# A change to a kernel

A Trainium2 kernel in raw Bass. Each change is traced through the code before it is run; then its result is given, and at the end why.

## The inputs

The reference program's inputs, by name, type and shape:

~~~text
L0_attn_x: float32 [4, 256, 256]
L0_attn_Wq: float32 [256, 256]
L0_attn_Wkv_down: float32 [64, 256]
L0_attn_Wk_up: float32 [256, 64]
L0_attn_Wv_up: float32 [256, 64]
L0_attn_Wo: float32 [256, 256]
L0_ffn_w_fc: float32 [1024, 256]
L0_ffn_w_proj: float32 [256, 1024]
~~~

## The kernel

This version passes the check below. Parts that the changes do not touch are left out, as marked.

~~~python
import concourse.bass as bass
from concourse import mybir
from contextlib import ExitStack
B, T, C, L, H, F = 4, 256, 256, 64, 16, 1024
HD = C // H
P = 128
WINDOW, SINK = 64, 4
TT_ = T // P
CC = C // P
FC = F // P
G = 4
NT = H // G
BLK = 64
VW = HD + 1
QB = 128.0
LN_EPS, FFN_EPS = 1e-5, 1e-6
BIAS_ROWS = BLK + 2 * H + SINK
MASKED = -(2.0 ** 100)
NORM = 2.0 ** 8
KV_SCALE = 2.0 ** -6
LEAST = 2.0 ** -32
def layer_kernel(nc, x, wq, wkv, wku, wvu, wo, wfc, wproj, c_idf, c_idh, c_idb, c_mask0, c_mask1,
                 c_msink, c_bias, c_mov, c_rowlo, c_gmask, c_vsmask, c_vsones, out):
    fp32 = mybir.dt.float32
    bf16, fp16 = mybir.dt.bfloat16, mybir.dt.float16
    ALU = mybir.AluOpType
    ACT = mybir.ActivationFunctionType
    AX = mybir.AxisListType
    ctx = ExitStack()
    with ctx:
        def sb(name, shape, dt):
            return ctx.enter_context(nc.sbuf_tensor(name, shape, dt))
        def sem(name):
            return ctx.enter_context(nc.semaphore(name))
        idf = sb("idf", [P, P], fp32)
# ... lines 36 to 43 left out
        gmask = sb("gmask", [P, G], fp32)
        vsmask = sb("vsmask", [H * SINK, H], fp32)
        ones = sb("ones", [P, P], fp32)
        neghalf = sb("neghalf", [P, 5], fp32)
        wq_r = sb("wq_r", [P, CC, C], fp32)
        wkv_r = sb("wkv_r", [L, C], fp32)
        wku_r = sb("wku_r", [P, CC, L], fp32)
        wvu_r = sb("wvu_r", [P, CC, L], fp32)
        wo_r = sb("wo_r", [P, CC, C], fp32)
        wfc_r = sb("wfc_r", [P, FC, C], fp32)
        wpr_r = sb("wpr_r", [P, CC, F], fp32)
        wqT = sb("wqT", [P, 2, CC, H, 2, HD], fp16)
        wkvT = sb("wkvT", [P, 2, CC, L], fp16)
        wkT = sb("wkT", [L, 2, H, 2, HD], fp16)
        wvT = sb("wvT", [L, 2, C], fp16)
        woT = sb("woT", [P, 2, CC, C], fp16)
        neg_t = sb("neg_t", [P, 2, FC * C], fp16)
        tern = sb("tern", [P, 2, FC * C], fp16)
        fcT = sb("fcT", [P, CC, F], fp16)
        prT = sb("prT", [P, FC, C], fp16)
        wsum = sb("wsum", [P, 2, FC], fp32)
# ... lines 65 to 68 left out
        wsq = sb("wsq", [P, 5, 2], fp32)
        junk = sb("junk", [P, 5, CC * C], bf16)
# ... lines 71 to 73 left out
        sc = sb("sc", [P, 5], fp32)
# ... lines 75 to 92 left out
        a1 = sb("a1", [P, TT_], fp32)
        txs = sb("txs", [P, TT_, C], fp32)
        xhT = sb("xhT", [P, CC, T], fp16)
        xlT = sb("xlT", [P, CC, T], fp16)
        thT = sb("thT", [P, CC, T], fp16)
        tlT = sb("tlT", [P, CC, T], fp16)
        latH = sb("latH", [L, T], fp16)
        latL = sb("latL", [L, T], fp16)
        latSH = sb("latSH", [L, H, SINK], fp16)
        latSL = sb("latSL", [L, H, SINK], fp16)
        qh = sb("qh", [P, NT * T], fp16)
        Q = sb("Q", [P, NT, T], fp16)
        KH = sb("KH", [P, NT, T], fp16)
        KL = sb("KL", [P, NT, T], fp16)
        BDH = sb("BDH", [P, NT, P], fp16)
        BDL = sb("BDL", [P, NT, P], fp16)
        VH = sb("VH", [P, 3, H, VW], fp16)
        VL = sb("VL", [P, 3, H, VW], fp16)
        vs32 = sb("vs32", [H * SINK, H, HD], fp32)
        VSH = sb("VSH", [H * SINK, H, VW], fp16)
        VSL = sb("VSL", [H * SINK, H, VW], fp16)
# ... lines 114 to 118 left out
        EH = sb("EH", [P, G, NT, T], fp16)
        EL = sb("EL", [P, G, NT, T], fp16)
        ES32 = sb("ES32", [H * SINK, T], fp32)
        ESH = sb("ESH", [H * SINK, T], fp16)
        ESL = sb("ESL", [H * SINK, T], fp16)
# ... lines 124 to 142 left out
        a2 = sb("a2", [P, TT_], fp32)
        t2h = sb("t2h", [P, TT_, FC, P], fp16)
        t2l = sb("t2l", [P, TT_, FC, P], fp16)
        ring = [ctx.enter_context(nc.psum_tensor(f"ring{i}", [P, 2, 512], fp32)) for i in range(3)]
        aux = ctx.enter_context(nc.psum_tensor("aux", [P, 512], fp32))
        acc = ctx.enter_context(nc.psum_tensor("acc", [P, 512], fp32))
        ps_wq, ps_wku, ps_wvu = ring[0][:, 0, :], ring[0][0:L, 1, 0:C], ring[0][0:L, 1, C:2 * C]
        ps_wkv, ps_wo = ring[1][:, 0, 0:CC * L], ring[1][:, 1, :]
        def stage(name, per):
            return sem(name), per, 0
        primed = []
        def primed_stage(name, per):
            primed.append(sem(name))
            return primed[-1], per, 1
        ld_id = sem("ld_id"); ld_const = sem("ld_const"); ld_wf = sem("ld_wf"); ld_wp = sem("ld_wp")
        ld_w = [sem(f"ld_w{n}") for n in ("q", "kv", "ku", "vu", "o")]
        ld_x = stage("ld_x", 16); ld_res = stage("ld_res", 16); st_out = primed_stage("st_out", 16)
        memsets = sem("memsets")
        N_SET = 8
        N_CONST = 16 * 11
# ... lines 163 to 170 left out
        lath_ok = stage("lath_ok", 2); latl_ok = stage("latl_ok", 2); qh_ok = stage("qh_ok", 1); q_ok = stage("q_ok", 1)
# ... lines 172 to 185 left out
        DF, DB = 7, 10
        dve_f = stage("dve_f", DF); dve_b = stage("dve_b", DB)
        def wait(eng, st, b, k=None):
            s, per, start = st
            v = b * per + (per if k is None else k) + start
            if not isinstance(v, int) or v > start:
                eng.wait_ge(s, v)
        def wait_before(eng, st, b):
            wait(eng, st, b, 0)
        def wait_apart(eng, st, b, k=None):
            wait(eng, st, b, k)
            if not isinstance(b, int):
                eng.sem_inc(passed, 1)
        x_v = x.rearrange("b (i p) c -> b p i c", p=P)
        out_v = out.rearrange("b (i p) c -> b p i c", p=P)
        USES = (
# ... lines 202 to 209 left out
        NU = len(USES)
        assert NU % 3 == 0
        AT = {(n, i): u for u, (n, i, _) in enumerate(USES)}
        def take(eng, name, i, b, back, front):
            u = AT[(name, i)]
            v, cur = u, True
            while True:
# ... lines 217 to 229 left out
                for st, k in USES[v][2]:
                    if cur:
                        wait(eng, st, b + 1 if is_front else b, k)
                    elif is_front:
                        wait(eng, st, b, k)
# ... lines 235 to 238 left out
        def hidden_slot(i, front):
            return ring[AT[("t2T", i)] % 3] if front else ring[AT[("p2", 1 + i)] % 3]
        def ffn_bank(front):
            return acc if front else ring[AT[("p2", 3)] % 3][:, 0, :]
        def schedule(eng, body):
            body(-2, False, False, True)
            body(-1, False, True, True)
            with eng.Fori(0, B - 2) as b:
                body(b, True, True, True)
            body(B - 2, True, True, False)
            body(B - 1, True, False, False)
        block = ctx.enter_context(nc.Block())
        @block.sync
        def _(sp):
            sp.dma_start(idf[:], c_idf).then_inc(ld_id, 16)
            sp.dma_start(xin[:], x_v[0]).then_inc(ld_x[0], 16)
            sp.dma_start(wku_r[:], wku.rearrange("(c p) k -> p c k", p=P)).then_inc(ld_w[2], 16)
            sp.dma_start(wo_r[:], wo.rearrange("(c p) k -> p c k", p=P)).then_inc(ld_w[4], 16)
            sp.dma_start(wfc_r[:], wfc.rearrange("(c p) k -> p c k", p=P)).then_inc(ld_wf, 16)
            sp.dma_start(wpr_r[:], wproj.rearrange("(c p) k -> p c k", p=P)).then_inc(ld_wp, 16)
            for dst, src in ((rowlo, c_rowlo), (gmask, c_gmask), (vsmask, c_vsmask), (idh, c_idh), (VSH, c_vsones),
                             (idb, c_idb), (mask0, c_mask0), (mask1, c_mask1), (msink, c_msink), (mov, c_mov),
                             (bias, c_bias)):
                view = dst[:].bitcast(mybir.dt.uint16) if dst.dtype == bf16 else dst[:]
                sp.dma_start(view, src).then_inc(ld_const, 16)
            def body(b, back, front, rows):
                if back:
                    wait_before(sp, xa_ok, b)
                    sp.dma_start(xres[:], x_v[b]).then_inc(ld_res[0], 16)
                    wait(sp, o_ok, b)
                    sp.dma_start(out_v[b], ob[:]).then_inc(st_out[0], 16)
            schedule(sp, body)
            wait(sp, st_out, B - 1)
        @block.gpsimd
        def _(pool):
            for n, (dst, v) in enumerate(((neghalf, -0.5), (wsq, 0.0), (ones, 1.0), (BDH, 0.0), (BDL, 0.0),
                                          (VH, 1.0), (VL, 0.0), (VSL, 0.0))):
                nc.gpsimd.memset(dst[:], v).then_inc(memsets, 1)
            pool.wait_ge(memsets, N_SET)
            for s in primed:
                pool.sem_inc(s, 1)
            def norms():
                pool.wait_ge(bounds, 1)
                nc.gpsimd.tensor_tensor(rsq[:], sq[:], neghalf[:], ALU.pow).then_inc(pool_pro, 1)
                pool.wait_ge(pool_pro, 1)
                nc.gpsimd.tensor_tensor(root[:], sq[:], rsq[:], ALU.mult).then_inc(roots, 1)
            def low_half(b, r):
                gp, tp = divmod(r, 2)
                wait(pool, ex, b, r + 1)
                wait(pool, exh, b, r + 1)
                if r == 0:
                    wait_before(pool, pv, b)
                at = (slice(None), slice(2 * gp, 2 * gp + 2), slice(2 * tp, 2 * tp + 2))
                nc.gpsimd.tensor_tensor(EL[at].rearrange("p g t q -> p g (t q)"), E32[:, r],
                                        EH[at].rearrange("p g t q -> p g (t q)"), ALU.subtract).then_inc(el_ok[0], 1)
            def body(b, back, front, rows):
# ... lines 295 to 341 left out
                if front:
                    if back:
                        wait(pool, pv, b)
                    wait_apart(pool, vs_ok, f, 1)
                    nc.gpsimd.tensor_copy(VSH[:, :, 0:HD], vs32[:]).then_inc(vs_ok[0], 1)
                    wait(pool, vs_ok, f, 2)
                    nc.gpsimd.tensor_tensor(VSL[:, :, 0:HD], vs32[:], VSH[:, :, 0:HD], ALU.subtract).then_inc(vs_ok[0], 1)
                if back:
                    wait(pool, ffn_ok, b)
# ... lines 351 to 356 left out
                    nc.gpsimd.tensor_tensor(ob[:], att[:], xff[:], ALU.add).then_inc(o_ok[0], 1)
            schedule(pool, body)
        @block.scalar
        def _(act):
            act.dma_start(wq_r[:], wq.rearrange("(c p) k -> p c k", p=P)).then_inc(ld_w[0], 16)
            act.dma_start(wkv_r[:], wkv).then_inc(ld_w[1], 16)
            act.dma_start(wvu_r[:], wvu.rearrange("(c p) k -> p c k", p=P)).then_inc(ld_w[3], 16)
            for n, w in enumerate((wq_r, wkv_r, wku_r, wvu_r, wo_r)):
                act.wait_ge(ld_w[n], 16)
                if n == 0:
                    act.wait_ge(memsets, N_SET)
                rows = w.shape[0]
                flat = w[:].rearrange("p a k -> p (a k)") if len(w.shape) == 3 else w[:]
                nc.scalar.activation(junk[0:rows, n, 0:flat.shape[1]], flat, ACT.Square, accum_out=wsq[0:rows, n, 0:1]).then_inc(w_sq, 1)
            wait(act, xn_ok, 0)
            act.dma_start(xin[:], x_v[1]).then_inc(ld_x[0], 16)
            act.wait_ge(scales, 1)
            act.wait_ge(w_tr, 2)
            nc.scalar.activation(wkvT[:, 0], ps_wkv.rearrange("p (c l) -> p c l", c=CC), ACT.Copy, scale=sc[:, 1:2]).then_inc(w_ev, 1)
            for c in range(CC):
                nc.scalar.activation(wqT[:, 0, c, :, :, :], ps_wq[:, c * C:(c + 1) * C].rearrange("p (h e) -> p h e", h=H).unsqueeze(2).to_broadcast([P, H, 2, HD]),
                                     ACT.Copy, scale=sc[:, 0:1]).then_inc(w_ev, 1)
            act.wait_ge(w_tr, 3)
            nc.scalar.activation(woT[:, 0], ps_wo.rearrange("p (c k) -> p c k", c=CC), ACT.Copy, scale=sc[:, 4:5]).then_inc(w_ev, 1)
            def up_weights():
                nc.scalar.activation(wkT[:, 0], ps_wku.rearrange("p (h e) -> p h e", h=H).unsqueeze(2).to_broadcast([L, H, 2, HD]),
                                     ACT.Copy, scale=sc[0:L, 2:3]).then_inc(w_ev, 1)
                nc.scalar.activation(wvT[:, 0], ps_wvu, ACT.Copy, scale=sc[0:L, 3:4]).then_inc(w_ev, 1)
            def body(b, back, front, rows):
                f = b + 1
                def exponentials(r):
                    gp, tp = divmod(r, 2)
                    at = (slice(None), slice(2 * gp, 2 * gp + 2), slice(2 * tp, 2 * tp + 2))
                    src = ring[AT[("p2", r)] % 3]
                    wait(act, s2, b, r + 1)
                    if r == 0:
                        wait_before(act, el_ok, b)
                    nc.scalar.activation(E32[:, r], src[:], ACT.Exp, scale=un[:, 0:1]).then_inc(ex[0], 1)
                    nc.scalar.activation(EH[at].rearrange("p g t q -> p g (t q)"), src[:], ACT.Exp, scale=un[:, 0:1]).then_inc(exh[0], 1)
                if back and rows:
                    wait(act, xn_ok, b + 1)
                    act.dma_start(xin[:], x_v[b + 2]).then_inc(ld_x[0], 16)
                if back:
                    for i in range(TT_):
# ... lines 401 to 404 left out
                        nc.scalar.activation(gl[:, i, :], ring[AT[("fc", i)] % 3][:].rearrange("p a n -> p (a n)"),
                                             ACT.Gelu, scale=a1[:, i:i + 1]).then_inc(gelu[0], 1)
                if front:
                    wait(act, tr_x, f)
                    src = ring[AT[("f_tr", 0)] % 3]
                    if back:
                        wait(act, mm_q, b)
                    nc.scalar.activation(xhT[:], src[:, 0, :].rearrange("p (c t) -> p c t", c=CC), ACT.Copy).then_inc(xh_ok[0], 1)
                    if back:
                        wait(act, fc, b)
                    nc.scalar.activation(thT[:], src[:, 1, :].rearrange("p (c t) -> p c t", c=CC), ACT.Copy).then_inc(th_ok[0], 1)
                    if not back:
                        up_weights()
                if back:
                    wait(act, s2s, b)
                    wait_before(act, pv, b)
                    for e in (ES32, ESH):
                        nc.scalar.activation(e[:], aux[0:H * SINK, 0:T], ACT.Exp, scale=un[0:H * SINK, 0:1]).then_inc(exs[0], 1)
                    for r in range(3):
                        exponentials(r)
                if front:
                    wait(act, mm_lat, f)
                    if back:
                        wait(act, mm_v, b)
                    nc.scalar.activation(latH[:], aux[0:L, 0:T], ACT.Copy).then_inc(lath_ok[0], 1)
                    nc.scalar.activation(latSH[:], aux[0:L, 0:SINK].unsqueeze(1).to_broadcast([L, H, SINK]),
                                         ACT.Copy).then_inc(lath_ok[0], 1)
                    if not back:
                        weights()
                if back:
                    exponentials(3)
                if front:
                    wait(act, mm_q, f)
                    if back:
                        wait(act, q_ok, b)
                    nc.scalar.activation(qh[:], ring[AT[("f_q", 0)] % 3][:].rearrange("p a n -> p (a n)"), ACT.Copy).then_inc(qh_ok[0], 1)
                    wait(act, mm_k, f)
                    if back:
                        wait(act, s2s, b)
                    nc.scalar.activation(KH[:].rearrange("p t n -> p (t n)"), ring[AT[("f_k", 0)] % 3][:].rearrange("p a n -> p (a n)"),
                                         ACT.Copy, scale=KV_SCALE).then_inc(kh_ok[0], 1)
                def hidden_high(i):
                    wait(act, tr_h, b, i + 1)
                    if i == 0:
                        wait_before(act, pr, b)
                    nc.scalar.activation(t2h[:, i].rearrange("p k n -> p (k n)"), hidden_slot(i, front)[:].rearrange("p a n -> p (a n)"),
                                         ACT.Copy).then_inc(t2h_ok[0], 1)
                if back:
                    hidden_high(0)
# ... lines 454 to 470 left out
                def transposed_high():
                    wait(act, tr_y, b)
                    wait_before(act, mm_wo, b)
                    nc.scalar.activation(yhT[:], aux[:].rearrange("p (c t) -> p c t", c=CC), ACT.Copy).then_inc(yh_ok[0], 1)
                def ffn_scaled(i):
                    wait(act, pr, b, i + 1)
                    wait(act, a2_ok, b, i + 1)
                    if i == 0:
                        wait_before(act, xa_ok, b)
                    nc.scalar.activation(ffn[:, i, :], ffn_bank(front)[:, i * C:(i + 1) * C], ACT.Copy, scale=a2[:, i:i + 1]).then_inc(ffn_ok[0], 1)
# ... lines 481 to 500 left out
            def weights():
                act.wait_ge(undo, 1)
                act.wait_ge(ld_wf, 16)
                for c in range(FC):
                    nc.scalar.activation(tern[:, 0, c * C:(c + 1) * C], wfc_r[:, c, :], ACT.Abs,
                                         accum_out=wsum[:, 0, c:c + 1]).then_inc(w_abs, 1)
            def weights_transposed():
                for c, src in enumerate((acc[:], aux[:])):
                    act.wait_ge(w_tr, 4 + c)
                    nc.scalar.activation(fcT[:, c, :], src.bitcast(fp16), ACT.Copy).then_inc(w_ev, 1)
                for j, src in enumerate((acc[:], aux[:])):
                    act.wait_ge(w_tr, 6 + j)
                    nc.scalar.activation(prT[:, 4 * j:4 * j + 4, :], src.bitcast(fp16).rearrange("p (k c) -> p k c", k=4),
                                         ACT.Copy).then_inc(w_ev, 1)
            schedule(act, body)
        @block.vector
        def _(dve):
            def flat(t):
                return t.rearrange("p a n -> p (a n)")
            pro = [0]
            def did_pro(ins):
                pro[0] += 1
                ins.then_inc(dve_pro, 1)
            def settle_pro():
                dve.wait_ge(dve_pro, pro[0])
            def squared_norms():
                dve.wait_ge(w_sqtot, 1)
                nc.vector.tensor_scalar(sq[:], acc[:, 0:10].rearrange("p (a c) -> p a c", a=5)[:, :, 0], LEAST, None, ALU.max).then_inc(bounds, 1)
            def scale_factors():
                dve.wait_ge(roots, 1)
                nc.vector.tensor_scalar(sc[:], rsq[:], NORM, None, ALU.mult).then_inc(scales, 1)
                did_pro(nc.vector.tensor_scalar(rr[:, 0:1], root[:, 0:1], root[:, 2:3], 1.0 / (NORM ** 2 * HD ** 0.5), ALU.mult, ALU.mult))
                did_pro(nc.vector.tensor_scalar(rr[:, 1:2], root[:, 4:5], root[:, 3:4], NORM ** -2, ALU.mult, ALU.mult))
                settle_pro()
                nc.vector.tensor_scalar(un[:], rr[:], root[:, 1:2], 1.0 / (NORM * KV_SCALE), ALU.mult, ALU.mult).then_inc(undo, 1)
            def weight_low_halves(up):
                def low(ev, k, lo, src, hi):
                    dve.wait_ge(w_ev, ev)
                    nc.vector.scalar_tensor_tensor(out=lo, in0=src, scalar=sc[0:src.shape[0], k:k + 1], in1=hi,
                                                   op0=ALU.mult, op1=ALU.subtract).then_inc(w_lo, 1)
                if not up:
                    low(1, 1, wkvT[:, 1], ps_wkv.rearrange("p (c l) -> p c l", c=CC), wkvT[:, 0])
                    for c in range(CC):
                        for d in range(2):
                            low(3, 0, wqT[:, 1, c, :, d, :], ps_wq[:, c * C:(c + 1) * C].rearrange("p (h e) -> p h e", h=H), wqT[:, 0, c, :, d, :])
                else:
                    low(4, 4, woT[:, 1], ps_wo.rearrange("p (c k) -> p c k", c=CC), woT[:, 0])
                    for d in range(2):
                        low(6, 2, wkT[:, 1, :, d, :], ps_wku.rearrange("p (h e) -> p h e", h=H), wkT[:, 0, :, d, :])
                    low(6, 3, wvT[:, 1], ps_wvu, wvT[:, 0])
            def weights():
                dve.wait_ge(w_tot, 1)
                did_pro(nc.vector.tensor_reduce(out=gam[:], in_=acc[:, 0:2 * FC].rearrange("p (a c) -> p a c", a=2), axis=AX.X, op=ALU.add))
                settle_pro()
                nc.vector.tensor_scalar(gam128[:], gam[:], 1.0 / (F * C * QB), None, ALU.mult).then_inc(means, 1)
                did_pro(nc.vector.tensor_scalar(thr[:], gam[:], 1.0 / (F * C), FFN_EPS, ALU.mult, ALU.add))
                settle_pro()
                nc.vector.tensor_scalar(nthr[:], thr[:], -0.5, None, ALU.mult).then_inc(w_thr, 1)
                nc.vector.tensor_scalar(thr[:], thr[:], 0.5, None, ALU.mult).then_inc(w_thr, 1)
            def weight_sums():
                dve.wait_ge(ld_wp, 16)
                nc.vector.tensor_reduce(out=wsum[:, 1, :], in_=flat(wpr_r).rearrange("p (a k) -> p a k", k=C), axis=AX.X, op=ALU.add,
                                        apply_absolute_value=True).then_inc(w_abs, 1)
            def ternary(n):
                w = flat((wfc_r, wpr_r)[n])
                if n == 0:
                    did_pro(nc.vector.tensor_scalar(neg_t[:, n], w, nthr[:, n:n + 1], None, ALU.is_lt))
                    settle_pro()
                    dve.wait_ge(w_thr, 2)
                else:
                    dve.wait_ge(w_neg, 1)
                nc.vector.scalar_tensor_tensor(out=tern[:, n], in0=w, scalar=thr[:, n:n + 1], in1=neg_t[:, n],
                                               op0=ALU.is_gt, op1=ALU.subtract).then_inc(w_tern, 1)
            def body(b, back, front, rows):
                f = b + 1
                steps = {"f": 0, "b": 0}
                def did(ins, w):
                    steps[w] += 1
                    ins.then_inc((dve_f if w == "f" else dve_b)[0], 1)
                def settle(w, how=wait):
                    how(dve, dve_f if w == "f" else dve_b, b + 2 if w == "f" else b, steps[w])
                def maxima(r):
                    wait(dve, s1, f, r + 1)
                    src = ring[AT[("f_p1", r)] % 3]
                    if r < 2:
                        nc.vector.tensor_reduce(out=mx[:, 0, 8 * r:8 * r + 8], in_=src[:].rearrange("p a (t k) -> p (a t) k", t=NT),
                                                axis=AX.X, op=ALU.max).then_inc(red1[0], 1)
                    else:
                        gp, tp = divmod(r - 2, 2)
                        o = mx[:, 1, :].rearrange("p (g t) -> p g t", g=G)[:, 2 * gp:2 * gp + 2, 2 * tp:2 * tp + 2]
                        nc.vector.tensor_reduce(out=o, in_=src[:, :, 0:2 * (T - BLK)].rearrange("p a (t k) -> p a t k", t=2),
                                                axis=AX.X, op=ALU.max).then_inc(red1[0], 1)
                n = b + 2
                def row_stats():
                    wait(dve, ld_x, n)
                    for i in range(TT_):
                        did(nc.vector.bn_stats(st1[:, i, :], xin[:, i, :]), "f")
                    settle("f", wait_apart)
                    for i in range(TT_):
                        nc.vector.bn_aggr(mv1[:, i, :], st1[:, i, :]).then_inc(var1[0], 1)
# ... lines 601 to 636 left out
                if back:
                    wait(dve, mT, b)
                    wait_before(dve, s2s, b)
                    nc.vector.tensor_copy(mov[BLK:BLK + 2 * H, :], aux[BLK:BLK + 2 * H, 0:T // 2].bitcast(bf16)).then_inc(mT_ok[0], 1)
                if not (back or front):
                    row_stats()
# ... lines 643 to 647 left out
                def hidden_centred(i):
                    wait(dve, gelu, b, i + 1)
                    for j in range(2):
                        did(nc.vector.bn_stats(sth[:, i, j, :], gl[:, i, 512 * j:512 * j + 512]), "b")
                    settle("b", wait_apart)
                    did(nc.vector.bn_aggr(mvh[:, i, :], flat(sth[:, i])), "b")
                    settle("b")
                    nc.vector.tensor_scalar(ch[:, i, :], gl[:, i, :], mvh[:, i, 0:1], None, ALU.subtract).then_inc(ch_ok[0], 1)
                def latents_low():
                    wait(dve, mm_lat, f)
                    wait(dve, lath_ok, f)
                    nc.vector.tensor_tensor(latL[:], aux[0:L, 0:T], latH[:], ALU.subtract).then_inc(latl_ok[0], 1)
                    nc.vector.tensor_tensor(latSL[:], aux[0:L, 0:SINK].unsqueeze(1).to_broadcast([L, H, SINK]), latSH[:], ALU.subtract).then_inc(latl_ok[0], 1)
                def hidden_scaled(i):
                    wait(dve, ch_ok, b, i + 1)
                    if i == 0:
                        wait_before(dve, a2_ok, b)
                    nc.vector.tensor_reduce(out=gh[:, i:i + 1], in_=ch[:, i, :], axis=AX.X, op=ALU.max,
                                            apply_absolute_value=True).then_inc(gh_ok[0], 1)
                    wait(dve, gh_ok, b, i + 1)
                    did(nc.vector.reciprocal(ghr[:, i:i + 1], gh[:, i:i + 1]), "b")
                    if i == 1 and front:
                        latents_low()
                    settle("b")
                    nc.vector.tensor_scalar(t2s[:, i, :], ch[:, i, :], ghr[:, i:i + 1], QB, ALU.mult, ALU.mult).then_inc(t2[0], 1)
                def hidden_low(i):
                    wait(dve, t2h_ok, b, i + 1)
                    nc.vector.tensor_tensor(t2l[:, i].rearrange("p k n -> p (k n)"), hidden_slot(i, front)[:].rearrange("p a n -> p (a n)"),
                                            t2h[:, i].rearrange("p k n -> p (k n)"), ALU.subtract).then_inc(t2l_ok[0], 1)
                if back:
                    hidden_centred(0)
                if front:
                    wait(dve, tr_x, f)
                    src = ring[AT[("f_tr", 0)] % 3]
                    wait(dve, xh_ok, f)
                    nc.vector.tensor_tensor(xlT[:], src[:, 0, :].rearrange("p (c t) -> p c t", c=CC), xhT[:], ALU.subtract).then_inc(xl_ok[0], 1)
                    wait(dve, th_ok, f)
                    nc.vector.tensor_tensor(tlT[:], src[:, 1, :].rearrange("p (c t) -> p c t", c=CC), thT[:], ALU.subtract).then_inc(tl_ok[0], 1)
# ... lines 686 to 780 left out
        def _(pe):
            def flat(t):
                return t.rearrange("p a n -> p (a n)")
            pe.wait_ge(ld_id, 16)
            pe.wait_ge(ld_w[0], 16)
            for c in range(CC):
                for r in range(CC):
                    last = nc.tensor.transpose(ps_wq[:, c * C + r * P:c * C + (r + 1) * P], wq_r[:, r, c * P:(c + 1) * P], idf[:])
            last.then_inc(w_tr, 1)
            pe.wait_ge(ld_w[1], 16)
            for c in range(CC):
                nc.tensor.transpose(ps_wkv[:, c * L:(c + 1) * L], wkv_r[:, c * P:(c + 1) * P], idf[0:L, 0:L])
            for n, (w, dst) in enumerate(((wku_r, ps_wku), (wvu_r, ps_wvu))):
                pe.wait_ge(ld_w[2 + n], 16)
                for r in range(CC):
                    last = nc.tensor.transpose(dst[:, r * P:(r + 1) * P], w[:, r, :], idf[:])
            last.then_inc(w_tr, 1)
            pe.wait_ge(ld_w[4], 16)
            for c in range(CC):
                for r in range(CC):
                    last = nc.tensor.transpose(ps_wo[:, c * C + r * P:c * C + (r + 1) * P], wo_r[:, r, c * P:(c + 1) * P], idf[:])
            last.then_inc(w_tr, 1)
            pe.wait_ge(w_sq, 5)
            nc.tensor.matmul(acc[:, 0:10], ones[:], flat(wsq), start=True, stop=True).then_inc(w_sqtot, 1)
            N_EV, N_LO = 6, 9
            HALVES = ((0, 0), (0, 1), (1, 0))
            def weight_totals():
                pe.wait_ge(w_abs, FC + 1)
                pe.wait_ge(bounds, 1)
                nc.tensor.matmul(acc[:, 0:2 * FC], ones[:], flat(wsum), start=True, stop=True).then_inc(w_tot, 1)
            def first_ternary():
                pe.wait_ge(w_tern, 1)
                pe.wait_ge(means, 1)
                wait(pe, latl_ok, 0)
                for c, dst in enumerate((acc[:], aux[:])):
                    for k in range(FC):
                        last = nc.tensor.transpose(dst.bitcast(fp16)[:, k * P:(k + 1) * P],
                                                   tern[:, 0, k * C + c * P:k * C + (c + 1) * P], idh[:])
                    last.then_inc(w_tr, 1)
            def second_ternary():
                pe.wait_ge(w_tern, 2)
                for j, dst in enumerate((acc[:], aux[:])):
                    pe.wait_ge(w_ev, N_EV + 1 + j)
                    for k in range(4):
                        for c in range(CC):
                            last = nc.tensor.transpose(dst.bitcast(fp16)[:, k * C + c * P:k * C + (c + 1) * P],
                                                       tern[:, 1, c * F + (4 * j + k) * P:c * F + (4 * j + k + 1) * P], idh[:])
                    last.then_inc(w_tr, 1)
            def body(b, back, front, rows):
                f = b + 1
                def slot(name, i=0):
                    return take(pe, name, i, b, back, front)
                def fc_tile(i):
                    if i == 0:
                        wait(pe, th_ok, b); wait(pe, tl_ok, b)
                    s = slot("fc", i)
                    for n in range(2):
                        for m, (c, src) in enumerate([(c, src) for src in (thT, tlT) for c in range(CC)]):
                            last = nc.tensor.matmul(s[:, n, :], src[:, c, i * P:(i + 1) * P], fcT[:, c, 512 * n:512 * n + 512],
                                                    start=(m == 0), stop=(m == 2 * CC - 1))
                    last.then_inc(fc[0], 1)
                def sink_scores(o):
                    wait(pe, bd_ok, f)
                    nc.tensor.matmul(o[:, 0:H * SINK], idb[:], msink[:], start=True, stop=False, skip_group_check=True)
                    for i in range(TT_):
                        for t in range(NT):
                            last = nc.tensor.matmul(o[:, i * H * SINK:(i + 1) * H * SINK], Q[:, t, i * P:(i + 1) * P], BDH[:, t, 0:H * SINK],
                                                    start=False, stop=(t == NT - 1), skip_group_check=True)
                    return last
# ... lines 850 to 869 left out
                def transposed_rows():
                    s = slot("f_tr")
                    wait(pe, xn_ok, f)
                    for c in range(CC):
                        for i in range(TT_):
                            nc.tensor.transpose(s[:, 0, c * T + i * P:c * T + (i + 1) * P], xn[:, i, c * P:(c + 1) * P], idf[:])
                    wait(pe, tx_ok, f)
                    for c in range(CC):
                        for i in range(TT_):
                            last = nc.tensor.transpose(s[:, 1, c * T + i * P:c * T + (i + 1) * P], txs[:, i, c * P:(c + 1) * P], idf[:])
                    last.then_inc(tr_x[0], 1)
                def latents():
                    wait(pe, xh_ok, f)
                    wait(pe, xl_ok, f)
                    if not back:
                        pe.wait_ge(w_lo, 1)
                    if back:
                        wait(pe, exs, b)
                    for n, (x_half, w_half) in enumerate(HALVES):
                        for c in range(CC):
                            last = nc.tensor.matmul(aux[0:L, 0:T], wkvT[:, w_half, c, :], (xhT, xlT)[x_half][:, c, :],
                                                    start=(n == 0 and c == 0), stop=(n == 2 and c == CC - 1))
                    last.then_inc(mm_lat[0], 1)
                if back:
                    fc_tile(0)
                    wait(pe, m_ok, b)
                    wait_before(pe, att_ok, b)
# ... lines 897 to 931 left out
                if front:
                    if not back:
                        transposed_rows()
                        latents()
                def q_products():
                    if not back:
                        pe.wait_ge(w_lo, 6)
                    s = slot("f_q")
                    for t in range(NT):
                        for n, (x_half, w_half) in enumerate(HALVES):
                            for c in range(CC):
                                last = nc.tensor.matmul(s[:, t // 2, (t % 2) * T:(t % 2 + 1) * T],
                                                        wqT[:, w_half, c, G * t:G * t + G].rearrange("p h d e -> p (h d e)"), (xhT, xlT)[x_half][:, c, :],
                                                        start=(n == 0 and c == 0), stop=(n == 2 and c == CC - 1), skip_group_check=True)
                    last.then_inc(mm_q[0], 1)
                def k_products():
                    wait(pe, lath_ok, f)
                    wait(pe, latl_ok, f)
                    if not back:
                        pe.wait_ge(w_lo, N_LO)
                    s = slot("f_k")
                    for t in range(NT):
                        for n, (l_half, w_half) in enumerate(HALVES):
                            last = nc.tensor.matmul(s[:, t // 2, (t % 2) * T:(t % 2 + 1) * T],
                                                    wkT[:, w_half, G * t:G * t + G].rearrange("p h d e -> p (h d e)"), (latH, latL)[l_half][:],
                                                    start=(n == 0), stop=(n == 2), skip_group_check=True)
                    last.then_inc(mm_k[0], 1)
                def hidden_transposed(i):
                    wait(pe, t2, b, i + 1)
                    if front:
                        slot("t2T", i)
                    else:
                        wait(pe, exh, b, 2 + i)
                    s = hidden_slot(i, front)
                    for k in range(FC):
                        last = nc.tensor.transpose(s[:, k // 4, (k % 4) * P:(k % 4 + 1) * P], t2s[:, i, k * P:(k + 1) * P], idf[:])
                    last.then_inc(tr_h[0], 1)
                def second_product(i):
                    wait(pe, t2h_ok, b, i + 1)
                    wait(pe, t2l_ok, b, i + 1)
                    o = ffn_bank(front)
                    if not front:
                        wait(pe, exh, b)
                    for k in range(FC):
                        for src in (t2h, t2l):
                            last = nc.tensor.matmul(o[:, i * C:(i + 1) * C], src[:, i, k, :], prT[:, k, :],
                                                    start=(k == 0 and src is t2h), stop=(k == FC - 1 and src is t2l), skip_group_check=True)
                    last.then_inc(pr[0], 1)
# ... lines 980 to 1000 left out
                if back:
# ... lines 1002 to 1006 left out
                    if front:
                        wait(pe, exh, b)
                        wait(pe, latl_ok, f)
                        values(EH, ESH, ((VH, VSH), (VL, VSL)), True)
                        hidden_transposed(1)
# ... lines 1012 to 1019 left out
                    wait(pe, els, b)
                    wait(pe, el_ok, b)
                    values(EL, ESL, ((VH, VSH),), False)
                if front:
                    s = slot("f_v")
                    for j in range(3):
                        for n, (l_half, w_half) in enumerate(HALVES):
                            last = nc.tensor.matmul(s[:, j // 2, (j % 2) * C:(j % 2 + 1) * C], (latH, latL)[l_half][:, BLK * j:BLK * j + P],
                                                    wvT[:, w_half], start=(n == 0), stop=(n == 2), skip_group_check=True)
                    for n, (l_half, w_half) in enumerate(HALVES):
                        last = nc.tensor.matmul(s[0:H * SINK, 1, C:2 * C], (latSH, latSL)[l_half][:].rearrange("p h s -> p (h s)"), wvT[:, w_half],
                                                start=(n == 0), stop=(n == 2), skip_group_check=True)
                    last.then_inc(mm_v[0], 1)
                if back:
                    wait(pe, y_ok, b)
                    for c in range(CC):
                        for i in range(TT_):
                            last = nc.tensor.transpose(aux[:, c * T + i * P:c * T + (i + 1) * P], y[:, i, c * P:(c + 1) * P], idf[:])
# ... lines 1038 to 1060 left out
def shape_constants():
    import numpy as np
    def bf16_bits(a):
        return (np.ascontiguousarray(a, np.float32).view(np.uint32) >> 16).astype(np.uint16)
# ... lines 1065 to 1074 left out
    k["c_msink"] = bf16_bits(np.tile(sink[0:P], (1, H)))
# ... lines 1076 to 1087 left out
    mov[0:BLK] = np.tile(np.eye(BLK), (1, T // BLK))
# ... lines 1089 to 1099 left out
_INS = ["L0_attn_x", "L0_attn_Wq", "L0_attn_Wkv_down", "L0_attn_Wk_up", "L0_attn_Wv_up", "L0_attn_Wo",
        "L0_ffn_w_fc", "L0_ffn_w_proj"]
def kernel(**inputs):
# ... lines 1103 to 1108 left out
    for name, a in {**given, **shape_constants()}.items():
        arrays[f"in_{name}"] = a
        args.append(nc.dram_tensor(f"in_{name}", a.shape, mybir.dt.from_np(a.dtype), kind="ExternalInput").ap())
    args.append(nc.dram_tensor("out_0", (B, T, C), mybir.dt.float32, kind="ExternalOutput").ap())
# ... lines 1113 to 1116 left out
~~~

## The check

Each version is built for the chip and then run in the instruction-level simulator with its race detector on. The run must end, and the outputs must be finite and agree with the reference within bounds. A version can fail by a data race, a semaphore race, a deadlock, NaN or inf, wrong values, a read of memory that it has not written, or a refusal by the build. The simulator fills memory that was never written with NaN and refuses most reads of bytes that still belong to an earlier tile. The race detector takes semaphore waits and drains, with what follows from them, as order. Queue order serves between TensorE's matmuls and transposes, except in the row-tile case below; on another engine it does not order a compute instruction's write after an earlier compute instruction's read, whatever the distance. It also counts as data races, when nothing orders them, two engines on one PSUM bank and 32-partition quadrant, reads included; two matmuls from different row tiles of one tiling mode into one bank and quadrant; and two Pool instructions in which different Q7 cores both read or both write the same 16 partitions, the cores being counted from each operand's start partition. A wait on an engine's compute instruction covers its earlier compute instructions. Most reads of SBUF or PSUM bytes last written under another tensor's name are refused, padding included.

## Change 1, to the kernel above

~~~diff
--- before.py
+++ after.py
@@ -53,9 +53,9 @@
         wfc_r = sb("wfc_r", [P, FC, C], fp32)
         wpr_r = sb("wpr_r", [P, CC, F], fp32)
         wqT = sb("wqT", [P, 2, CC, H, 2, HD], fp16)
-        wkvT = sb("wkvT", [P, 2, CC, L], fp16)
-        wkT = sb("wkT", [L, 2, H, 2, HD], fp16)
-        wvT = sb("wvT", [L, 2, C], fp16)
+        wkvT = sb("wkvT", [P, 2, CC, 2, L], fp16)
+        wkT = sb("wkT", [P, 2, H, 2, HD], fp16)
+        wvT = sb("wvT", [P, 2, C], fp16)
         woT = sb("woT", [P, 2, CC, C], fp16)
         neg_t = sb("neg_t", [P, 2, FC * C], fp16)
         tern = sb("tern", [P, 2, FC * C], fp16)
@@ -96,10 +96,8 @@
         xlT = sb("xlT", [P, CC, T], fp16)
         thT = sb("thT", [P, CC, T], fp16)
         tlT = sb("tlT", [P, CC, T], fp16)
-        latH = sb("latH", [L, T], fp16)
-        latL = sb("latL", [L, T], fp16)
-        latSH = sb("latSH", [L, H, SINK], fp16)
-        latSL = sb("latSL", [L, H, SINK], fp16)
+        lat = sb("lat", [P, T], fp16)
+        latS = sb("latS", [P, H, SINK], fp16)
         qh = sb("qh", [P, NT * T], fp16)
         Q = sb("Q", [P, NT, T], fp16)
         KH = sb("KH", [P, NT, T], fp16)
@@ -146,7 +144,7 @@
         ring = [ctx.enter_context(nc.psum_tensor(f"ring{i}", [P, 2, 512], fp32)) for i in range(3)]
         aux = ctx.enter_context(nc.psum_tensor("aux", [P, 512], fp32))
         acc = ctx.enter_context(nc.psum_tensor("acc", [P, 512], fp32))
-        ps_wq, ps_wku, ps_wvu = ring[0][:, 0, :], ring[0][0:L, 1, 0:C], ring[0][0:L, 1, C:2 * C]
+        ps_wq, ps_wku, ps_wvu = ring[0][:, 0, :], ring[0][:, 1, 0:C], ring[0][:, 1, C:2 * C]
         ps_wkv, ps_wo = ring[1][:, 0, 0:CC * L], ring[1][:, 1, :]
         def stage(name, per):
             return sem(name), per, 0
@@ -372,16 +370,16 @@
             act.dma_start(xin[:], x_v[1]).then_inc(ld_x[0], 16)
             act.wait_ge(scales, 1)
             act.wait_ge(w_tr, 2)
-            nc.scalar.activation(wkvT[:, 0], ps_wkv.rearrange("p (c l) -> p c l", c=CC), ACT.Copy, scale=sc[:, 1:2]).then_inc(w_ev, 1)
+            nc.scalar.activation(wkvT[:, 0], ps_wkv.rearrange("p (c l) -> p c l", c=CC).unsqueeze(2).to_broadcast([P, CC, 2, L]), ACT.Copy, scale=sc[:, 1:2]).then_inc(w_ev, 1)
             for c in range(CC):
                 nc.scalar.activation(wqT[:, 0, c, :, :, :], ps_wq[:, c * C:(c + 1) * C].rearrange("p (h e) -> p h e", h=H).unsqueeze(2).to_broadcast([P, H, 2, HD]),
                                      ACT.Copy, scale=sc[:, 0:1]).then_inc(w_ev, 1)
             act.wait_ge(w_tr, 3)
             nc.scalar.activation(woT[:, 0], ps_wo.rearrange("p (c k) -> p c k", c=CC), ACT.Copy, scale=sc[:, 4:5]).then_inc(w_ev, 1)
             def up_weights():
-                nc.scalar.activation(wkT[:, 0], ps_wku.rearrange("p (h e) -> p h e", h=H).unsqueeze(2).to_broadcast([L, H, 2, HD]),
-                                     ACT.Copy, scale=sc[0:L, 2:3]).then_inc(w_ev, 1)
-                nc.scalar.activation(wvT[:, 0], ps_wvu, ACT.Copy, scale=sc[0:L, 3:4]).then_inc(w_ev, 1)
+                nc.scalar.activation(wkT[:, 0], ps_wku.rearrange("p (h e) -> p h e", h=H).unsqueeze(2).to_broadcast([P, H, 2, HD]),
+                                     ACT.Copy, scale=sc[:, 2:3]).then_inc(w_ev, 1)
+                nc.scalar.activation(wvT[:, 0], ps_wvu, ACT.Copy, scale=sc[:, 3:4]).then_inc(w_ev, 1)
             def body(b, back, front, rows):
                 f = b + 1
                 def exponentials(r):
@@ -426,8 +424,8 @@
                     wait(act, mm_lat, f)
                     if back:
                         wait(act, mm_v, b)
-                    nc.scalar.activation(latH[:], aux[0:L, 0:T], ACT.Copy).then_inc(lath_ok[0], 1)
-                    nc.scalar.activation(latSH[:], aux[0:L, 0:SINK].unsqueeze(1).to_broadcast([L, H, SINK]),
+                    nc.scalar.activation(lat[:], aux[:, 0:T], ACT.Copy).then_inc(lath_ok[0], 1)
+                    nc.scalar.activation(latS[:], aux[:, 0:SINK].unsqueeze(1).to_broadcast([P, H, SINK]),
                                          ACT.Copy).then_inc(lath_ok[0], 1)
                     if not back:
                         weights()
@@ -539,7 +537,8 @@
                     nc.vector.scalar_tensor_tensor(out=lo, in0=src, scalar=sc[0:src.shape[0], k:k + 1], in1=hi,
                                                    op0=ALU.mult, op1=ALU.subtract).then_inc(w_lo, 1)
                 if not up:
-                    low(1, 1, wkvT[:, 1], ps_wkv.rearrange("p (c l) -> p c l", c=CC), wkvT[:, 0])
+                    for d in range(2):
+                        low(1, 1, wkvT[:, 1, :, d, :], ps_wkv.rearrange("p (c l) -> p c l", c=CC), wkvT[:, 0, :, d, :])
                     for c in range(CC):
                         for d in range(2):
                             low(3, 0, wqT[:, 1, c, :, d, :], ps_wq[:, c * C:(c + 1) * C].rearrange("p (h e) -> p h e", h=H), wqT[:, 0, c, :, d, :])
@@ -656,8 +655,8 @@
                 def latents_low():
                     wait(dve, mm_lat, f)
                     wait(dve, lath_ok, f)
-                    nc.vector.tensor_tensor(latL[:], aux[0:L, 0:T], latH[:], ALU.subtract).then_inc(latl_ok[0], 1)
-                    nc.vector.tensor_tensor(latSL[:], aux[0:L, 0:SINK].unsqueeze(1).to_broadcast([L, H, SINK]), latSH[:], ALU.subtract).then_inc(latl_ok[0], 1)
+                    nc.vector.tensor_tensor(lat[L:P], aux[L:P, 0:T], lat[L:P], ALU.subtract).then_inc(latl_ok[0], 1)
+                    nc.vector.tensor_tensor(latS[L:P], aux[L:P, 0:SINK].unsqueeze(1).to_broadcast([L, H, SINK]), latS[L:P], ALU.subtract).then_inc(latl_ok[0], 1)
                 def hidden_scaled(i):
                     wait(dve, ch_ok, b, i + 1)
                     if i == 0:
@@ -793,7 +792,7 @@
             for n, (w, dst) in enumerate(((wku_r, ps_wku), (wvu_r, ps_wvu))):
                 pe.wait_ge(ld_w[2 + n], 16)
                 for r in range(CC):
-                    last = nc.tensor.transpose(dst[:, r * P:(r + 1) * P], w[:, r, :], idf[:])
+                    last = nc.tensor.transpose(dst[:, r * P:(r + 1) * P], w[:, r, :].unsqueeze(1).to_broadcast([P, 2, L]), idf[:])
             last.then_inc(w_tr, 1)
             pe.wait_ge(ld_w[4], 16)
             for c in range(CC):
@@ -802,8 +801,9 @@
             last.then_inc(w_tr, 1)
             pe.wait_ge(w_sq, 5)
             nc.tensor.matmul(acc[:, 0:10], ones[:], flat(wsq), start=True, stop=True).then_inc(w_sqtot, 1)
-            N_EV, N_LO = 6, 9
+            N_EV, N_LO = 6, 10
             HALVES = ((0, 0), (0, 1), (1, 0))
+            STACKED = ((0, P), (1, L))
             def weight_totals():
                 pe.wait_ge(w_abs, FC + 1)
                 pe.wait_ge(bounds, 1)
@@ -882,12 +882,12 @@
                     wait(pe, xh_ok, f)
                     wait(pe, xl_ok, f)
                     if not back:
-                        pe.wait_ge(w_lo, 1)
+                        pe.wait_ge(w_lo, 2)
                     if back:
                         wait(pe, exs, b)
                     for n, (x_half, w_half) in enumerate(HALVES):
                         for c in range(CC):
-                            last = nc.tensor.matmul(aux[0:L, 0:T], wkvT[:, w_half, c, :], (xhT, xlT)[x_half][:, c, :],
+                            last = nc.tensor.matmul(aux[:, 0:T], wkvT[:, w_half, c].rearrange("p d l -> p (d l)"), (xhT, xlT)[x_half][:, c, :],
                                                     start=(n == 0 and c == 0), stop=(n == 2 and c == CC - 1))
                     last.then_inc(mm_lat[0], 1)
                 if back:
@@ -951,10 +951,10 @@
                         pe.wait_ge(w_lo, N_LO)
                     s = slot("f_k")
                     for t in range(NT):
-                        for n, (l_half, w_half) in enumerate(HALVES):
+                        for w_half, rows_ in STACKED:
                             last = nc.tensor.matmul(s[:, t // 2, (t % 2) * T:(t % 2 + 1) * T],
-                                                    wkT[:, w_half, G * t:G * t + G].rearrange("p h d e -> p (h d e)"), (latH, latL)[l_half][:],
-                                                    start=(n == 0), stop=(n == 2), skip_group_check=True)
+                                                    wkT[0:rows_, w_half, G * t:G * t + G].rearrange("p h d e -> p (h d e)"), lat[0:rows_],
+                                                    start=(w_half == 0), stop=(w_half == 1), skip_group_check=True)
                     last.then_inc(mm_k[0], 1)
                 def hidden_transposed(i):
                     wait(pe, t2, b, i + 1)
@@ -1023,12 +1023,12 @@
                 if front:
                     s = slot("f_v")
                     for j in range(3):
-                        for n, (l_half, w_half) in enumerate(HALVES):
-                            last = nc.tensor.matmul(s[:, j // 2, (j % 2) * C:(j % 2 + 1) * C], (latH, latL)[l_half][:, BLK * j:BLK * j + P],
-                                                    wvT[:, w_half], start=(n == 0), stop=(n == 2), skip_group_check=True)
-                    for n, (l_half, w_half) in enumerate(HALVES):
-                        last = nc.tensor.matmul(s[0:H * SINK, 1, C:2 * C], (latSH, latSL)[l_half][:].rearrange("p h s -> p (h s)"), wvT[:, w_half],
-                                                start=(n == 0), stop=(n == 2), skip_group_check=True)
+                        for w_half, rows_ in STACKED:
+                            last = nc.tensor.matmul(s[:, j // 2, (j % 2) * C:(j % 2 + 1) * C], lat[0:rows_, BLK * j:BLK * j + P],
+                                                    wvT[0:rows_, w_half], start=(w_half == 0), stop=(w_half == 1), skip_group_check=True)
+                    for w_half, rows_ in STACKED:
+                        last = nc.tensor.matmul(s[0:H * SINK, 1, C:2 * C], latS[0:rows_].rearrange("p h s -> p (h s)"), wvT[0:rows_, w_half],
+                                                start=(w_half == 0), stop=(w_half == 1), skip_group_check=True)
                     last.then_inc(mm_v[0], 1)
                 if back:
                     wait(pe, y_ok, b)
~~~

### Trace

1. The hunks in order:
   - `wkvT` gains a duplicate axis; `wkT` and `wvT` grow to 128 partitions.
   - `latH`/`latL` become `lat` [128,256]; `latSH`/`latSL` become `latS` [128,16,4].
   - `ps_wku` and `ps_wvu` cover all partitions of ring[0] bank 1.
   - ACT evacuates the duplicated weights.
   - ACT writes `lat` and `latS` from `aux[:]`.
   - DVE makes two `wkvT` low halves.
   - DVE subtracts in place on rows 64..127 of `lat` and `latS`.
   - PE transposes a step-0 broadcast of wku/wvu.
   - `N_LO` 9→10, and `STACKED` is new.
   - `latents` waits `w_lo` 2 and writes `aux[:, 0:T]`.
   - The k, v and sink-v products use two matmuls instead of three.

2. Arithmetic. Old sum: H·Wh + H·Wl + L·Wh. New `(0, P)`: K=128, `lat` rows 0..63 = H and 64..127 = L, against `wkT[0:128, 0]`, which must hold Wh in both halves. New `(1, L)`: K=64, H·Wl. The three terms match. The rows `wkT[64:128, 1]` are written and unread.

3. Do both halves hold the same Wh? `w[:, r, :].unsqueeze(1).to_broadcast([P, 2, L])` has 128 columns, column 64+l equal to column l. The transpose against `idf` puts wku column l on output partitions l and 64+l. `dst[:, r*P:(r+1)*P]` is [128,128] fp32, and r = 0,1 fill 256 columns. ACT then copies 128 partitions with `sc[:, 2:3]`. Every row of `sc` holds the same totals, since `ones` is [P,P]. Halves agree.

4. Is that transpose operand legal? It is a stationary fp32 operand with free pattern [0,2],[1,64] and dim 0 stepping one row; partitions still come from dim 0 only. The other printed transposes use two-dimensional inputs, so a builder shape check on rank would be the exposure. The Trainium skill does not say a repeated read is barred in a source. No printed line refuses it; it stays as residual risk.

5. `wkvT[:, 0]` is [P,2,2,64]; the source broadcast is [P,CC,2,L]. `wkvT[:, w_half, c].rearrange("p d l -> p (d l)")` is contiguous, 128 columns, so `aux` partitions l and 64+l get identical latents. Both d copies of the low half are made by the loop `for d in range(2)`.

6. `w_lo` counts. Not up: 2 + 4 = 6. Up: 1 (wo) + 2 (wk) + 1 (wv) = 4, total 10 = `N_LO`. `latents` waits 2: both `wkvT` low writes. `q_products` waits 6: before the change 6 meant wkv, four wq and wo; now it means two wkv and four wq, still every wq write. k waits 10, covering wk, wv and wo. DVE alone increments it. `w_ev`: 1+2+1+2 = 6 = `N_EV`, unchanged, so `w_ev` 7 and 8 for the ternary stage still fit.

7. Bank conflict in ring[0] bank 1? ACT's `up_weights` reads both halves; DVE's `low(6, ...)` waits `w_ev` 6, after both reads. DVE reading `ps_wq` is in bank 0. PE wrote bank 1 before `w_tr` 2, and ACT waits `w_tr` 2 and 3. The same instructions as before, merely wider, so the ring handover that guards one guards all partitions (the `take` body is partly left out, but works on whole slots).

8. The widened `aux` write is the serious place. Quadrants 2 and 3 were untouched by `latents`. DVE reads `aux[BLK:BLK+2*H, 0:T//2]`, partitions 64..95, into `mov`. Can `latents(f)` overwrite it or meet it in the bank? In a middle trip b=0, f=1: `latents` waits `exs` b; ACT raises that after `wait(act, s2s, b)`. The `mov` copy carries `wait_before(dve, s2s, b)`, which only makes sense if the s2s product reads `mov`; that product must therefore follow `mT_ok` b. The chain is mov copy → mT_ok → s2s → exs → latents. The PE wait itself lies in lines left out. On the printed lines nothing contradicts it.

9. Quadrant 3 of `aux`: an earlier user is the y transpose over `aux[:]`, read by `yhT` and the y low half. Any write of the mT transpose or s2s into the same bank already had to follow those whole instructions, each covering 128 partitions. `latents` comes later on PE, so it inherits that. Its `start=True` clears four quadrants; are groups open there? mT is complete before its copy, and s2s before `exs`. None open.

10. After `latents`: ACT reads `aux[:]`, both instructions counted in `lath_ok` (2 per trip). DVE waits `lath_ok` in full, then reads `aux[64:128]`. ACT and DVE do not overlap in the bank. The next `aux` writer in trip -1 is `first_ternary`, which waits `latl_ok` 0. In later trips it is `values`, after `k_products` waited `lath_ok` and `latl_ok`. The waits suffice for the wider reads too.

11. In-place `lat[L:P] = aux[L:P] - lat[L:P]`: output and in1 are the identical access pattern, one element each, so each value is read before being replaced. One PSUM input only; both SBUF/PSUM operands start at 64 and span 64 partitions. `latS[L:P]` takes `aux[L:P, 0:SINK]` broadcast to [64,16,4]; its fp16 high half came from the same broadcast. ACT's write precedes by `lath_ok`.

12. May PE read `lat` before the low half replaces the high? k waits `latl_ok` f; v products come later on PE. Next trip's ACT write waits `mm_v` b, and `mm_v` follows the wait on `latl_ok`, so the DVE write and PE reads of the old data are ordered. For f=0 no earlier user exists.

13. K=128 then K=64 into one bank: both start at row 0. `values` already takes `ESH`, on 64 rows, beside 128-row `EH`; and the array position is row 0 in both modes, so this is not two row tiles of one mode. PE matmuls complete in program order, so accumulation holds: start on w_half 0, stop on w_half 1. Moving widths are 256, and v slices at j=2 end at 128+128=256, in bounds. The sink product is 64 columns of `latS` into 64 output partitions.

14. Space: `wkvT` +512 B, `lat` −512 B, `latS` −128 B; wk and wv reserve the same bytes per partition. Net shrinkage.

15. Weighing. No certain fault found. The riskiest new access is the `aux[:, 0:T]` write over the max rows at partitions 64..95, closed by `wait(pe, exs, b)` through s2s. Second is the step-0 transpose input. The forecast is a pass.

Verdict before the run: it passes the check (chance of passing: 83 in 100).

### Result

The version was refused by the build.

~~~text
AssertionError: matmul: the stationary operand (lhsT) lowers to [[128, 128], [0, 2], [1, 64]], which must be a [K, M] pattern with exactly one free dimension (got 3 dims including the partition dim); slice or rearrange lhsT so its free dims merge (the compiler back end: "RHS AP can only have one free dimension")
  line 1113, in kernel: layer_kernel(nc, *args)
  line 779, in layer_kernel: @block.tensor
  line 795, in _: last = nc.tensor.transpose(dst[:, r * P:(r + 1) * P], w[:, r, :].unsqueeze(1).to_broadcast([P, 2, L]), idf[:])
~~~

## Trying a fix

The build's message names the `wku_r`/`wvu_r` transpose that the change rewrote. Step 4 saw its pattern but left it as a risk. `[0, 2]` and `[1, 64]` cannot merge: after column 63 the pattern returns to column 0, while `lhsT` may have only one free dimension. The repair can put the same 64 rows on both PSUM halves from plain operands. Two transposes, into partitions 0..63 and 64..127, do so without a second staged copy.

The doubled `wkvT` low half also shifts a count that step 6 accepted. The old `w_lo` 6 covered `wkvT`, four `wqT` writes and `woT`; now `woT` is seventh. Its read of `ps_wo` in `ring[1]` likely guards the `f_q` slot, whose mapping is left out, so `q_products` must wait for 7.

~~~diff
--- before.py
+++ after.py
@@ -793,5 +793,6 @@
                 pe.wait_ge(ld_w[2 + n], 16)
                 for r in range(CC):
-                    last = nc.tensor.transpose(dst[:, r * P:(r + 1) * P], w[:, r, :].unsqueeze(1).to_broadcast([P, 2, L]), idf[:])
+                    for d in range(2):
+                        last = nc.tensor.transpose(dst[d * L:(d + 1) * L, r * P:(r + 1) * P], w[:, r, :], idf[:])
             last.then_inc(w_tr, 1)
             pe.wait_ge(ld_w[4], 16)
@@ -936,5 +937,5 @@
                 def q_products():
                     if not back:
-                        pe.wait_ge(w_lo, 6)
+                        pe.wait_ge(w_lo, 7)
                     s = slot("f_q")
                     for t in range(NT):
~~~

Each transpose now has 64 contiguous stationary columns, and its output starts at partition 0 or 64, a legal column tile. All contract over 128 rows, so no different row tiles meet, and the last one still raises `w_tr`. Waiting for 7 restores the old coverage; DVE reaches it before the 10 already required. No space is added. The remaining risks are the builder's treatment of an fp32 transpose at partition 64 and the left-out `w_lo` waits; a pass is likely. Chance of passing: 80 in 100.

The patched version was refused by the build.

~~~text
DOES NOT COMPILE: (Matmult: I-1143)Source Kernel "kernel:"File "kernel.py",line 796 [INTERNAL_ERROR] [NCC_IBIR151] PSUM partition on transpose matrix multiplication outputs must be 0, got partition 64 instead!
[cut]
~~~

### A second try, on top of the first

The first try cured the free-dimension refusal, but its patch fell short: the build now reaches a rule on where transposes write. Its message asks output partition 0 and got 64. That 64 is `d * L` at `d = 1`, from the transpose into `dst[d * L:(d + 1) * L, ...]`. Only that patch set this off.

Both rules leave one form: one transpose whose stationary operand holds 128 adjacent columns and whose output starts at 0. So the duplicate must exist in SBUF. Widening `wku_r` and `wvu_r` to `2 * L` columns and loading each weight twice supplies it. Their semaphores then reach 32, which ACT and PE must await. The squared norm would count each weight twice; a scale of `0.5 ** 0.5` inside `Square` restores its sum.

~~~diff
--- before.py
+++ after.py
@@ -48,6 +48,6 @@
         wq_r = sb("wq_r", [P, CC, C], fp32)
         wkv_r = sb("wkv_r", [L, C], fp32)
-        wku_r = sb("wku_r", [P, CC, L], fp32)
-        wvu_r = sb("wvu_r", [P, CC, L], fp32)
+        wku_r = sb("wku_r", [P, CC, 2 * L], fp32)
+        wvu_r = sb("wvu_r", [P, CC, 2 * L], fp32)
         wo_r = sb("wo_r", [P, CC, C], fp32)
         wfc_r = sb("wfc_r", [P, FC, C], fp32)
@@ -251,5 +251,6 @@
             sp.dma_start(idf[:], c_idf).then_inc(ld_id, 16)
             sp.dma_start(xin[:], x_v[0]).then_inc(ld_x[0], 16)
-            sp.dma_start(wku_r[:], wku.rearrange("(c p) k -> p c k", p=P)).then_inc(ld_w[2], 16)
+            for d in range(2):
+                sp.dma_start(wku_r[:, :, d * L:(d + 1) * L], wku.rearrange("(c p) k -> p c k", p=P)).then_inc(ld_w[2], 16)
             sp.dma_start(wo_r[:], wo.rearrange("(c p) k -> p c k", p=P)).then_inc(ld_w[4], 16)
             sp.dma_start(wfc_r[:], wfc.rearrange("(c p) k -> p c k", p=P)).then_inc(ld_wf, 16)
@@ -359,12 +360,14 @@
             act.dma_start(wq_r[:], wq.rearrange("(c p) k -> p c k", p=P)).then_inc(ld_w[0], 16)
             act.dma_start(wkv_r[:], wkv).then_inc(ld_w[1], 16)
-            act.dma_start(wvu_r[:], wvu.rearrange("(c p) k -> p c k", p=P)).then_inc(ld_w[3], 16)
+            for d in range(2):
+                act.dma_start(wvu_r[:, :, d * L:(d + 1) * L], wvu.rearrange("(c p) k -> p c k", p=P)).then_inc(ld_w[3], 16)
             for n, w in enumerate((wq_r, wkv_r, wku_r, wvu_r, wo_r)):
-                act.wait_ge(ld_w[n], 16)
+                act.wait_ge(ld_w[n], 32 if n in (2, 3) else 16)
                 if n == 0:
                     act.wait_ge(memsets, N_SET)
                 rows = w.shape[0]
                 flat = w[:].rearrange("p a k -> p (a k)") if len(w.shape) == 3 else w[:]
-                nc.scalar.activation(junk[0:rows, n, 0:flat.shape[1]], flat, ACT.Square, accum_out=wsq[0:rows, n, 0:1]).then_inc(w_sq, 1)
+                nc.scalar.activation(junk[0:rows, n, 0:flat.shape[1]], flat, ACT.Square, scale=0.5 ** 0.5 if n in (2, 3) else 1.0,
+                                     accum_out=wsq[0:rows, n, 0:1]).then_inc(w_sq, 1)
             wait(act, xn_ok, 0)
             act.dma_start(xin[:], x_v[1]).then_inc(ld_x[0], 16)
@@ -791,8 +794,7 @@
                 nc.tensor.transpose(ps_wkv[:, c * L:(c + 1) * L], wkv_r[:, c * P:(c + 1) * P], idf[0:L, 0:L])
             for n, (w, dst) in enumerate(((wku_r, ps_wku), (wvu_r, ps_wvu))):
-                pe.wait_ge(ld_w[2 + n], 16)
+                pe.wait_ge(ld_w[2 + n], 32)
                 for r in range(CC):
-                    for d in range(2):
-                        last = nc.tensor.transpose(dst[d * L:(d + 1) * L, r * P:(r + 1) * P], w[:, r, :], idf[:])
+                    last = nc.tensor.transpose(dst[:, r * P:(r + 1) * P], w[:, r, :], idf[:])
             last.then_inc(w_tr, 1)
             pe.wait_ge(ld_w[4], 16)
~~~

Each transpose is now a plain 128-by-128 one, like those of `wq_r`, so both refusals should end. Every wait on the two semaphores counts both loads, and `junk` has room for 256 columns. The widened tiles take 1024 more bytes per partition, 896 net of what the change saved; the left-out tiles hide the total, but space likely suffices. The main remaining risk is a fault that the refused builds have hidden in the stacked products or the slot handovers. Chance of passing: 80 in 100.

The patched version passed the check.

The build accepts the patched version and the check passes; it was not run on a chip. The fault is cured at the cost of a second load of `wku` and of `wvu` and of SBUF space. "128 adjacent columns" overstates it: one free dimension is required, so a fixed step would merge too. Nor do the rules leave one form only: the 64-column transposes of the kernel above meet both, and a DMA could then copy the lower halves of `wkT` and `wvT` to partitions 64 to 127; that was not tried. The first forecast's "a legal column tile" fails for these fp32 transposes. The wait for 7 rests on a guess at left-out slots; no run tested it alone.

## Why change 1 failed

The build's rule decides: a stationary operand's free dimensions must merge into one, which needs an outer step equal to the inner step times its count, here 1 × 64; a broadcast steps 0. Before the change, `w[:, r, :]` was one run.

The first try met a second rule of the build, on output partitions: an fp32 transpose must start at 0. A real duplicate in SBUF meets both and cures the fault for the check.

On a chip. The build refuses this version, so no program exists and nothing reaches a chip.

The trace in hindsight. Step 4 failed. It named the right operand, even a builder check on rank as the exposure, and then left it as residual risk on "No printed line refuses it". It tested the repeated read and the partition rule, not whether the free dimensions merge. The printed code gave a hint: stationary operands are flattened, as in `wkT[:, w_half, G * t:G * t + G].rearrange("p h d e -> p (h d e)")`, and the change itself does so for `wkvT`. Step 15 inherits this: it ranks the refused operand second among the risks and forecasts a pass.

Step 6 counts correctly but is incomplete. It noted that `w_lo` 6 once included the `woT` low half, but asked only about wq writes. That increment, now the seventh, marks the DVE read of `ps_wo` in `ring[1]`, which `f_q` likely overwrites; its slot lies in the left-out `USES`. The patched version waits for 7. No run shows whether 6 races.

To carry over. When a view, a broadcast above all, becomes the data operand of a PE transpose or the stationary operand of a matmul, write out its steps and counts and check that the free dimensions merge into one; check also that an fp32 transpose's output starts at partition 0. When increments are added ahead of others on a counted semaphore, recount which instruction each old threshold used to cover, reads of PSUM included.
